# Staging the shifted layer input in a private arena tile before the GpSimd high/low split

A Trainium2 kernel in raw Bass, reviewed for correctness before it was run.

## The reference

~~~python
import numpy as np
import jax
import jax.numpy as jnp
def _softmax(x, axis=-1):
    return jax.nn.softmax(x, axis=axis)
def _gelu(x):
    return jax.nn.gelu(x, approximate=True)
def _silu(x):
    return jax.nn.silu(x)
def _sigmoid(x):
    return jax.nn.sigmoid(x)
def _layernorm(x, axis=-1, eps=1e-05):
    m = jnp.mean(x, axis=axis, keepdims=True)
    v = jnp.var(x, axis=axis, keepdims=True)
    return (x - m) / jnp.sqrt(v + eps)
def _scatter_add(tgt, idx, src, axis=0):
    return tgt.at[idx].add(src)
def _segment_sum(src, seg, n):
    return jax.ops.segment_sum(src, seg, n)
kernel_name = 'mk_macaron_d1_jaxref_r8_d94de5'
def setup_inputs(seed: int=0):
    np.random.seed(seed)
    _w = jnp.asarray
    def _L0_attn_setup():
        import jax, jax.numpy as jnp
        import numpy as np
        import math
        B, T, C = (2, 256, 128)
        NH = 16
        HD = C // NH
        def _rope_factor(T, d, dtype):
            theta = 1.0 / 10000.0 ** (2.0 * jnp.arange(0, d // 2, dtype=jnp.float32) / d)
            seq = jnp.arange(1, T + 1, dtype=jnp.float32)
            ang = jnp.einsum('n,d->nd', seq, theta)
            ang = jnp.concatenate([ang, ang], axis=-1)
            return (jnp.cos(ang) + jnp.sin(ang)).astype(dtype)
        key = jax.random.key(seed)
        ks = jax.random.split(key, 5)
        s = 0.02
        return {'x': jax.random.normal(ks[0], (B, T, C), dtype=jnp.float32), 'W_attn': jax.random.normal(ks[1], (3 * C, C), dtype=jnp.float32) * s, 'b_attn': jax.random.normal(ks[2], (3 * C,), dtype=jnp.float32) * s, 'W_proj': jax.random.normal(ks[3], (C, C), dtype=jnp.float32) * s, 'b_proj': jax.random.normal(ks[4], (C,), dtype=jnp.float32) * s}
    _L0_attn_in = _L0_attn_setup()
    def _L0_ffn_setup():
        import jax, jax.numpy as jnp
        import numpy as np
        DIM = 128
        DEPTH = 2
        HEADS = 8
        DIM_HEAD = 64
        WINDOW = 64
        INNER = HEADS * DIM_HEAD
        HID = int(DIM * 4 * 2 / 3)
        B, N = (2, 1024)
        QK_SCALE = 8.0
        def shift_token(t):
            t1, t2 = jnp.split(t, 2, axis=-1)
            t2 = jnp.pad(t2, ((0, 0), (1, 0), (0, 0)))[:, :-1]
            return jnp.concatenate([t1, t2], axis=-1)
        def l2norm(t):
            return t / jnp.clip(jnp.linalg.norm(t, axis=-1, keepdims=True), 1e-12)
        def rotate_half(x):
            x1, x2 = jnp.split(x, 2, axis=-1)
            return jnp.concatenate([-x2, x1], axis=-1)
        def rotary_xpos(q, k):
            n = q.shape[-2]
            half_idx = jnp.arange(0, DIM_HEAD, 2, dtype=jnp.float32)
            inv_freq = 1.0 / 10000.0 ** (half_idx / DIM_HEAD)
            t = jnp.arange(n, dtype=jnp.float32)
            freqs = t[:, None] * inv_freq[None, :]
            freqs = jnp.concatenate([freqs, freqs], axis=-1)
            base = (half_idx + 0.4 * DIM_HEAD) / (1.4 * DIM_HEAD)
            power = (t - n // 2) / float(WINDOW // 2)
            scale = base[None, :] ** power[:, None]
            scale = jnp.concatenate([scale, scale], axis=-1)
            cos, sin = (jnp.cos(freqs), jnp.sin(freqs))
            q = q * cos * scale + rotate_half(q) * sin * scale
            k = k * cos / scale + rotate_half(k) * sin / scale
            return (q, k)
        def local_attention(q, k, v):
            b, h, n, d = q.shape
            w = n // WINDOW
            bq = q.reshape(b, h, w, WINDOW, d) * QK_SCALE
            bk = k.reshape(b, h, w, WINDOW, d)
            bv = v.reshape(b, h, w, WINDOW, d)
            def look_around(t):
                p = jnp.pad(t, ((0, 0), (0, 0), (1, 0), (0, 0), (0, 0)))
                return jnp.concatenate([p[:, :, :w], p[:, :, 1:]], axis=3)
            bk, bv = (look_around(bk), look_around(bv))
            bt = jnp.arange(n).reshape(w, WINDOW)
            btp = jnp.pad(bt, ((1, 0), (0, 0)), constant_values=-1)
            btk = jnp.concatenate([btp[:w], btp[1:]], axis=1)
            sim = jnp.einsum('bhwid,bhwjd->bhwij', bq, bk)
            i = bt[:, :, None]
            j = btk[:, None, :]
            mask = (i < j) | (i > j + WINDOW) | (j == -1)
            sim = jnp.where(mask, -jnp.finfo(sim.dtype).max, sim)
            attn = jax.nn.softmax(sim, axis=-1)
            out = jnp.einsum('bhwij,bhwjd->bhwid', attn, bv)
            return out.reshape(b, h, n, d)
        def _layer(x, wqkv, qs, ksc, wo, lg, lb, w1, b1, w2, b2):
            b, n, _ = x.shape
            h = shift_token(x)
            qkv = h @ wqkv
            q, k, v = jnp.split(qkv, 3, axis=-1)
            to_heads = lambda t: t.reshape(b, n, HEADS, DIM_HEAD).transpose(0, 2, 1, 3)
            q, k, v = (to_heads(q), to_heads(k), to_heads(v))
            q = l2norm(q) * qs
            k = l2norm(k) * ksc
            q, k = rotary_xpos(q, k)
            o = local_attention(q, k, v)
            o = o.transpose(0, 2, 1, 3).reshape(b, n, INNER)
            x = x + o @ wo
            h = shift_token(x)
            mu = h.mean(-1, keepdims=True)
            var = h.var(-1, keepdims=True)
            h = (h - mu) / jnp.sqrt(var + 1e-05) * lg + lb
            h = h @ w1 + b1
            a, g = jnp.split(h, 2, axis=-1)
            h = a * jax.nn.gelu(g, approximate=False)
            x = x + h @ w2 + b2
            return x
        key = jax.random.key(seed)
        ks = jax.random.split(key, 6)
        return {'x': jax.random.normal(ks[0], (B, N, DIM), jnp.float32), 'wqkv': jax.random.normal(ks[1], (DEPTH, DIM, 3 * INNER), jnp.float32) * 0.02, 'q_scale': jnp.ones((DEPTH, DIM_HEAD), jnp.float32), 'k_scale': jnp.ones((DEPTH, DIM_HEAD), jnp.float32), 'wo': jax.random.normal(ks[2], (DEPTH, INNER, DIM), jnp.float32) * 0.02, 'ln_g': jnp.ones((DEPTH, DIM), jnp.float32), 'ln_b': jnp.zeros((DEPTH, DIM), jnp.float32), 'w1': jax.random.normal(ks[3], (DEPTH, DIM, 2 * HID), jnp.float32) * 0.02, 'b1': jnp.zeros((DEPTH, 2 * HID), jnp.float32), 'w2': jax.random.normal(ks[4], (DEPTH, HID, DIM), jnp.float32) * 0.02, 'b2': jnp.zeros((DEPTH, DIM), jnp.float32)}
    _L0_ffn_in = _L0_ffn_setup()
    _d = {'L0_attn_x': _L0_attn_in['x'], 'L0_attn_W_attn': _L0_attn_in['W_attn'], 'L0_attn_b_attn': _L0_attn_in['b_attn'], 'L0_attn_W_proj': _L0_attn_in['W_proj'], 'L0_attn_b_proj': _L0_attn_in['b_proj'], 'L0_ffn_wqkv': _L0_ffn_in['wqkv'], 'L0_ffn_q_scale': _L0_ffn_in['q_scale'], 'L0_ffn_k_scale': _L0_ffn_in['k_scale'], 'L0_ffn_wo': _L0_ffn_in['wo'], 'L0_ffn_ln_g': _L0_ffn_in['ln_g'], 'L0_ffn_ln_b': _L0_ffn_in['ln_b'], 'L0_ffn_w1': _L0_ffn_in['w1'], 'L0_ffn_b1': _L0_ffn_in['b1'], 'L0_ffn_w2': _L0_ffn_in['w2'], 'L0_ffn_b2': _L0_ffn_in['b2']}
    _x0 = _d['L0_attn_x']
    _d['L0_attn_x'] = jax.random.normal(jax.random.fold_in(jax.random.key(seed), 1), (4, 512, 128), dtype=_x0.dtype)
    del _x0
    return _d
def reference(L0_attn_x, L0_attn_W_attn, L0_attn_b_attn, L0_attn_W_proj, L0_attn_b_proj, L0_ffn_wqkv, L0_ffn_q_scale, L0_ffn_k_scale, L0_ffn_wo, L0_ffn_ln_g, L0_ffn_ln_b, L0_ffn_w1, L0_ffn_b1, L0_ffn_w2, L0_ffn_b2):
    def _L0_attn_ref(x, W_attn, b_attn, W_proj, b_proj):
        import jax, jax.numpy as jnp
        import numpy as np
        import math
        B, T, C = (2, 256, 128)
        NH = 16
        HD = C // NH
        def _rope_factor(T, d, dtype):
            theta = 1.0 / 10000.0 ** (2.0 * jnp.arange(0, d // 2, dtype=jnp.float32) / d)
            seq = jnp.arange(1, T + 1, dtype=jnp.float32)
            ang = jnp.einsum('n,d->nd', seq, theta)
            ang = jnp.concatenate([ang, ang], axis=-1)
            return (jnp.cos(ang) + jnp.sin(ang)).astype(dtype)
        Bs, Ts, Cs = x.shape
        qkv = x @ W_attn.T + b_attn
        q, k, v = jnp.split(qkv, 3, axis=-1)
        def to_heads(t):
            return t.reshape(Bs, Ts, NH, HD).transpose(0, 2, 1, 3)
        q, k, v = (to_heads(q), to_heads(k), to_heads(v))
        f = _rope_factor(Ts, HD, x.dtype)
        q = q * f
        k = k * f
        att = jnp.einsum('bhqd,bhkd->bhqk', q, k) * (1.0 / math.sqrt(HD))
        causal = jnp.tril(jnp.ones((Ts, Ts), dtype=bool))
        att = jnp.where(causal, att, jnp.finfo(att.dtype).min)
        att = jax.nn.softmax(att, axis=-1)
        y = jnp.einsum('bhqk,bhkd->bhqd', att, v)
        y = y.transpose(0, 2, 1, 3).reshape(Bs, Ts, Cs)
        y = y @ W_proj.T + b_proj
        return y
    def _L0_ffn_ref(x, wqkv, q_scale, k_scale, wo, ln_g, ln_b, w1, b1, w2, b2):
        import jax, jax.numpy as jnp
        import numpy as np
        DIM = 128
        DEPTH = 2
        HEADS = 8
        DIM_HEAD = 64
        WINDOW = 64
        INNER = HEADS * DIM_HEAD
        HID = int(DIM * 4 * 2 / 3)
        B, N = (2, 1024)
        QK_SCALE = 8.0
        def shift_token(t):
            t1, t2 = jnp.split(t, 2, axis=-1)
            t2 = jnp.pad(t2, ((0, 0), (1, 0), (0, 0)))[:, :-1]
            return jnp.concatenate([t1, t2], axis=-1)
        def l2norm(t):
            return t / jnp.clip(jnp.linalg.norm(t, axis=-1, keepdims=True), 1e-12)
        def rotate_half(x):
            x1, x2 = jnp.split(x, 2, axis=-1)
            return jnp.concatenate([-x2, x1], axis=-1)
        def rotary_xpos(q, k):
            n = q.shape[-2]
            half_idx = jnp.arange(0, DIM_HEAD, 2, dtype=jnp.float32)
            inv_freq = 1.0 / 10000.0 ** (half_idx / DIM_HEAD)
            t = jnp.arange(n, dtype=jnp.float32)
            freqs = t[:, None] * inv_freq[None, :]
            freqs = jnp.concatenate([freqs, freqs], axis=-1)
            base = (half_idx + 0.4 * DIM_HEAD) / (1.4 * DIM_HEAD)
            power = (t - n // 2) / float(WINDOW // 2)
            scale = base[None, :] ** power[:, None]
            scale = jnp.concatenate([scale, scale], axis=-1)
            cos, sin = (jnp.cos(freqs), jnp.sin(freqs))
            q = q * cos * scale + rotate_half(q) * sin * scale
            k = k * cos / scale + rotate_half(k) * sin / scale
            return (q, k)
        def local_attention(q, k, v):
            b, h, n, d = q.shape
            w = n // WINDOW
            bq = q.reshape(b, h, w, WINDOW, d) * QK_SCALE
            bk = k.reshape(b, h, w, WINDOW, d)
            bv = v.reshape(b, h, w, WINDOW, d)
            def look_around(t):
                p = jnp.pad(t, ((0, 0), (0, 0), (1, 0), (0, 0), (0, 0)))
                return jnp.concatenate([p[:, :, :w], p[:, :, 1:]], axis=3)
            bk, bv = (look_around(bk), look_around(bv))
            bt = jnp.arange(n).reshape(w, WINDOW)
            btp = jnp.pad(bt, ((1, 0), (0, 0)), constant_values=-1)
            btk = jnp.concatenate([btp[:w], btp[1:]], axis=1)
            sim = jnp.einsum('bhwid,bhwjd->bhwij', bq, bk)
            i = bt[:, :, None]
            j = btk[:, None, :]
            mask = (i < j) | (i > j + WINDOW) | (j == -1)
            sim = jnp.where(mask, -jnp.finfo(sim.dtype).max, sim)
            attn = jax.nn.softmax(sim, axis=-1)
            out = jnp.einsum('bhwij,bhwjd->bhwid', attn, bv)
            return out.reshape(b, h, n, d)
        def _layer(x, wqkv, qs, ksc, wo, lg, lb, w1, b1, w2, b2):
            b, n, _ = x.shape
            h = shift_token(x)
            qkv = h @ wqkv
            q, k, v = jnp.split(qkv, 3, axis=-1)
            to_heads = lambda t: t.reshape(b, n, HEADS, DIM_HEAD).transpose(0, 2, 1, 3)
            q, k, v = (to_heads(q), to_heads(k), to_heads(v))
            q = l2norm(q) * qs
            k = l2norm(k) * ksc
            q, k = rotary_xpos(q, k)
            o = local_attention(q, k, v)
            o = o.transpose(0, 2, 1, 3).reshape(b, n, INNER)
            x = x + o @ wo
            h = shift_token(x)
            mu = h.mean(-1, keepdims=True)
            var = h.var(-1, keepdims=True)
            h = (h - mu) / jnp.sqrt(var + 1e-05) * lg + lb
            h = h @ w1 + b1
            a, g = jnp.split(h, 2, axis=-1)
            h = a * jax.nn.gelu(g, approximate=False)
            x = x + h @ w2 + b2
            return x
        for l in range(DEPTH):
            x = _layer(x, wqkv[l], q_scale[l], k_scale[l], wo[l], ln_g[l], ln_b[l], w1[l], b1[l], w2[l], b2[l])
        return x
    x = L0_attn_x
    x = x + 0.5 * _L0_ffn_ref(_layernorm(x, axis=-1), L0_ffn_wqkv, L0_ffn_q_scale, L0_ffn_k_scale, L0_ffn_wo, L0_ffn_ln_g, L0_ffn_ln_b, L0_ffn_w1, L0_ffn_b1, L0_ffn_w2, L0_ffn_b2)
    x = x + _L0_attn_ref(_layernorm(x, axis=-1), L0_attn_W_attn, L0_attn_b_attn, L0_attn_W_proj, L0_attn_b_proj)
    x = x + 0.5 * _L0_ffn_ref(_layernorm(x, axis=-1), L0_ffn_wqkv, L0_ffn_q_scale, L0_ffn_k_scale, L0_ffn_wo, L0_ffn_ln_g, L0_ffn_ln_b, L0_ffn_w1, L0_ffn_b1, L0_ffn_w2, L0_ffn_b2)
    return x
_drawn_inputs = setup_inputs
def setup_inputs(seed=0):
    import zlib
    import numpy as np
    out = dict(_drawn_inputs(seed))
    spreads = {'L0_ffn_q_scale': (1.0, 0.6),
     'L0_ffn_k_scale': (1.0, 0.6),
     'L0_ffn_ln_g': (1.0, 0.6),
     'L0_ffn_ln_b': (0.0, 0.8),
     'L0_ffn_b1': (0.0, 0.8),
     'L0_ffn_b2': (0.0, 0.1)}
    factors = {'L0_attn_W_attn': 8.0,
     'L0_attn_b_attn': 8.0,
     'L0_attn_W_proj': 8.0,
     'L0_attn_b_proj': 12.327,
     'L0_ffn_wqkv': 3.174,
     'L0_ffn_wo': 3.167,
     'L0_ffn_w1': 5.295,
     'L0_ffn_w2': 5.209}
    for name, (base, spread) in spreads.items():
        noise = np.random.default_rng([zlib.crc32(name.encode()), seed]).standard_normal(out[name].shape)
        drawn = base * np.exp(spread * noise) if base else spread * noise
        out[name] = jnp.asarray(drawn.astype(out[name].dtype))
    for name, factor in factors.items():
        out[name] = (out[name] * factor).astype(out[name].dtype)
    return out
~~~

## The kernel before

This version passed the check below.

Parts that the change does not touch are left out, as marked.

~~~python
import math
import concourse.bass as bass
from concourse import mybir
from contextlib import ExitStack
import numpy as np
BATCH, SEQ, DIM = 4, 512, 128
HEADS, DH, WIN = 8, 64, 64
INNER = HEADS * DH
LAYERS = 2
HID = int(DIM * 4 * 2 / 3)
TILES = SEQ // 128
HB = [114, 114, HID - 228]
HO = [0, 114, 228]
NH, HD = 16, DIM // 16
BIG = -1e30
ARENA = 27216
C_ID, C_CEN, C_ONE, C_F = 0, 128, 256, 384
C_KEPT = C_F + 2 * SEQ
C_MF, C_MS, C_CS, C_CT = (C_KEPT + 128 * i for i in range(4))
C_COS = C_KEPT + 512
C_SIN = C_COS + 2 * SEQ // 2
C_ALL = C_SIN + 2 * SEQ // 2
V_B1, V_B2, V_G, V_B, V_Q, V_V, V_P, V_O = 0, 12, 14, 16, 18, 20, 21, 22
def b1_column(l, a, m):
    return V_B1 + 4 * m + 2 * l + a
def constants():
    c = np.zeros((128, C_ALL), np.float32)
    i = np.arange(128)
    c[:, C_ID:C_ID + 128] = np.eye(128)
    c[:, C_CEN:C_CEN + 128] = np.eye(128) - 1.0 / 128
    c[:, C_ONE:C_ONE + 128] = 1.0 / 128
    q, col = i[:64, None], i[None, :]
    first = np.where(col < 64, col <= q, col >= q + 64)
    second = (col >= q) & (col <= q + 64)
    start = first & (col < 64)
    c[:, C_MS:C_MS + 128] = np.where(np.concatenate([first, second]), 0, BIG)
    c[:, C_MF:C_MF + 128] = np.where(np.concatenate([start, second]), 0, BIG)
    c[:, C_CS:C_CS + 128] = np.where(i[None, :] <= i[:, None], 0, BIG)
    c[:, C_CT:C_CT + 128] = np.where(i[None, :] >= i[:, None], 0, BIG)
    half = np.arange(0, DH, 2, dtype=np.float32)
    inv = (np.float32(1.0) / np.float32(10000.0) ** (half / np.float32(DH))).astype(np.float32)
    t = np.arange(SEQ, dtype=np.float32)
    fr = (t[:, None] * inv[None, :]).astype(np.float32)
    fr = np.concatenate([fr, fr], -1).astype(np.float64)
    base = ((half + 0.4 * DH) / (1.4 * DH)).astype(np.float32).astype(np.float64)
    sc = base[None, :] ** ((t.astype(np.float64) - SEQ // 2) / float(WIN // 2))[:, None]
    sc = np.concatenate([sc, sc], -1)
    sign = np.where(np.arange(DH) < DH // 2, -1.0, 1.0)
    for h, (s, g) in enumerate(((sc, 8.0), (1 / sc, 1.0))):
        cos = np.cos(fr) * s * g * 256.0
        sin = np.sin(fr) * s * g * 256.0 * sign
        for j in range(TILES):
            o = j * 128 + h * DH
            c[:, C_COS + o:C_COS + o + DH] = cos[j * 128:(j + 1) * 128]
            c[:, C_SIN + o:C_SIN + o + DH] = sin[j * 128:(j + 1) * 128]
    th = (1.0 / 10000.0 ** (2.0 * np.arange(0, HD // 2, dtype=np.float32) / HD)).astype(np.float32)
    ang = (np.arange(1, SEQ + 1, dtype=np.float32)[:, None] * th[None, :]).astype(np.float32)
    ang = np.concatenate([ang, ang], -1).astype(np.float64)
    f = np.repeat((np.cos(ang) + np.sin(ang)).T, NH, axis=0)
    c[:, C_F:C_F + SEQ] = f / math.sqrt(HD)
    c[:, C_F + SEQ:C_KEPT] = f
    return c
def macaron(nc, x, W_attn, b_attn, W_proj, b_proj, wqkv, q_scale, k_scale, wo, ln_g, ln_b,
            w1, b1, w2, b2, cst, out):
    F, BF = mybir.dt.float32, mybir.dt.bfloat16
    FR = mybir.dt.float32r
    ALU, ACT, AX = mybir.AluOpType, mybir.ActivationFunctionType, mybir.AxisListType.X
    ctx = ExitStack()
    with ctx:
        def sb(name, shape, dt=F):
            return ctx.enter_context(nc.sbuf_tensor(name, shape, dt))
        def sem(name):
            return ctx.enter_context(nc.semaphore(name))
        PS = ctx.enter_context(nc.psum_tensor("PS", [128, 8, 512], F))
        qk_ps = PS[:, 0:2, :].rearrange("p a n -> p (a n)")
        v_ps = PS[:, 2, :]
        sc_ps = PS[:, 3:5, :].rearrange("p a n -> p (a n)")
        tr_ps = PS[:, 5:7, :].rearrange("p a n -> p (a n)")
        o_ps = PS[:, 7, :]
        C = sb("C", [128, C_KEPT])
        ident, centre, mean = C[:, 0:128], C[:, 128:256], C[:, 256:384]
        cb = sb("cb", [128, 5, 128], BF)
        identb, mask_start, mask_inner, mask_qk, mask_kq = (cb[:, i, :] for i in range(5))
        cc = sb("cc", [128, 2])
        xT = sb("xT", [128, BATCH, SEQ])
        yT = sb("yT", [128, BATCH, SEQ + 2])
        zT = sb("zT", [128, BATCH, SEQ + 2])
        wqkv_s = sb("wqkv_s", [128, LAYERS, 3 * INNER])
        wq_low = sb("wq_low", [128, LAYERS, 3 * INNER])
        h_in = sb("h_in", [128, 2, 2, 128])
        wo_s = sb("wo_s", [128, LAYERS, 4, DIM])
        w1_s = sb("w1_s", [128, LAYERS, 2 * HID])
        w2_s = sb("w2_s", [128, LAYERS, 3, DIM])
        vecs = sb("vecs", [128, 23])
        qks = sb("qks", [128, LAYERS, 2, DH])
        cosT = sb("cosT", [128, LAYERS, TILES, 2, DH])
        sinT = sb("sinT", [128, LAYERS, TILES, 2, DH])
        wqkT = sb("wqkT", [128, 3, DIM])
        wpT = sb("wpT", [128, DIM])
        hn = sb("hn", [128, SEQ])
        hc = sb("hc", [128, SEQ])
        nsq = sb("nsq", [128, BATCH, SEQ])
        rstd = sb("rstd", [128, BATCH, SEQ])
        arena = sb("arena", [128, ARENA])
        at = [0]
        def carve(*shape):
            n = int(np.prod(shape))
            v = arena[:, at[0]:at[0] + n]
            at[0] += n
            if len(shape) == 2:
                v = v.rearrange("p (a b) -> p a b", a=shape[0])
            if len(shape) == 3:
                v = v.rearrange("p (a b c) -> p a b c", a=shape[0], b=shape[1])
            if len(shape) == 4:
                v = v.rearrange("p (a b c d) -> p a b c d", a=shape[0], b=shape[1], c=shape[2])
            return v
        sq = carve(1024)
        nrm = carve(3, 16)
        rn = carve(16)
        qn = carve(1024)
        rs = carve(1024)
        rc = carve(1024)
        qr = carve(1024)
        qz = carve(HEADS, 128)
        kT = carve(2, 4, 128)
        v_s = carve(4, INNER)
        vm = carve(2, INNER)
        p_s = carve(2, HEADS, 128)
        nmax = carve(2, HEADS)
        den = carve(2, HEADS)
        rden = carve(2, HEADS)
        pT = carve(HEADS, 128)
        oT = carve(4, 128)
        u_s = carve(3, SEQ)
        layer_words = at[0]
        at[0] = 0
        V_SLOT = TILES * NH * (HD + 1) + 32
        stacks_1 = carve(2 * NH * SEQ // 2 + V_SLOT)
        pe_s = carve(6, 1280)
        mx = carve(4, 16)
        mres = carve(128)
        mpart = carve(3 * 64)
        osb = carve(SEQ)
        rec = carve(TILES, 4)
        ytok = carve(TILES, DIM)
        yaT = carve(SEQ)
        beyond = max(layer_words, at[0])
        at[0] = beyond
        stacks_0 = carve(2 * NH * SEQ // 2 + V_SLOT)
        assert at[0] <= ARENA
        def stack(k, i):
            n = NH * SEQ // 2
            return (stacks_0, stacks_1)[k][:, i * n:(i + 1) * n]
        def v_slot(k):
            return (stacks_0, stacks_1)[k][:, NH * SEQ:]
        def v_heads(k):
            return v_slot(k)[:, 0:TILES * NH * (HD + 1)].rearrange("p (t h d) -> p t h d", t=TILES, h=NH)
        qstb, kstb = ([stack(k, i).bitcast(BF).rearrange("p (h t) -> p h t", h=NH) for k in range(2)]
                      for i in range(2))
        qkf = rstd[:, 1:3, :]
        partb = nsq[:, 1:4, :].bitcast(BF).rearrange("p i (c t) -> p i c t", c=2)
        mpartb = mpart.bitcast(BF).rearrange("p (i t) -> p i t", i=3)
        xin = arena[:, 0:2048].rearrange("p (n f) -> p n f", f=DIM)
        otok = arena[:, beyond:beyond + BATCH * SEQ].rearrange("p (b n) -> p b n", b=BATCH)
        rows = arena[0:22, beyond + 512:beyond + 640]
        wq_in = arena[:, beyond + 3584:beyond + 6656].rearrange("p (l n) -> p l n", l=LAYERS)
        wa = arena[:, beyond:beyond + 512].rearrange("p (n f) -> p n f", f=DIM)
        CS = arena[:, beyond + 1024:beyond + 1024 + C_ALL - C_KEPT]
        scr = nc.dram_tensor("scr", (3, 2, 128, SEQ), BF, kind="Internal").ap()
        scrm = nc.dram_tensor("scrm", (3, NH, TILES, 128), BF, kind="Internal").ap()
        x_loaded = sem("x_loaded")
        first_loaded = sem("first_loaded")
        rest_loaded = sem("rest_loaded")
        rows_loaded = sem("rows_loaded")
        rows_zero = sem("rows_zero")
        vecs_ps = sem("vecs_ps")
        vecs_done = sem("vecs_done")
        masks_done = sem("masks_done")
        xt_ps = sem("xt_ps")
        scaled = sem("scaled")
        tables_done = sem("tables_done")
        folded = sem("folded")
        w_ps = sem("w_ps")
        w_done = sem("w_done")
        bias_ps = sem("bias_ps")
        eps_set = sem("eps_set")
        zeroed = sem("zeroed")
        hi_done = sem("hi_done")
        h_ready = sem("h_ready")
        w_hi = sem("w_hi")
        w_split = sem("w_split")
        w_again = sem("w_again")
        qkv_done = sem("qkv_done")
        sq_done = sem("sq_done")
        v_ready = sem("v_ready")
        ss_done = sem("ss_done")
        ssc_done = sem("ssc_done")
        lnq_done = sem("lnq_done")
        r_done = sem("r_done")
        qn_done = sem("qn_done")
        rots_done = sem("rots_done")
        rotc_done = sem("rotc_done")
        qr_done = sem("qr_done")
        kr_done = sem("kr_done")
        qktr_done = sem("qktr_done")
        qzhi_done = sem("qzhi_done")
        qzlo_done = sem("qzlo_done")
        kt_done = sem("kt_done")
        sc_done = sem("sc_done")
        max_done = sem("max_done")
        exp_done = sem("exp_done")
        rden_done = sem("rden_done")
        pn_done = sem("pn_done")
        pttr_done = sem("pttr_done")
        pta_done = sem("pta_done")
        ptd_done = sem("ptd_done")
        pv_done = sem("pv_done")
        oev_done = sem("oev_done")
        wo_done = sem("wo_done")
        z_done = sem("z_done")
        vm_done = sem("vm_done")
        cen_done = sem("cen_done")
        hc_done = sem("hc_done")
        csq_done = sem("csq_done")
        var_done = sem("var_done")
        lnr_done = sem("lnr_done")
        rstd_done = sem("rstd_done")
        hn_done = sem("hn_done")
        g_done = sem("g_done")
        gl_done = sem("gl_done")
        a_done = sem("a_done")
        u_done = sem("u_done")
        w2_done = sem("w2_done")
        y_ready = sem("y_ready")
        x_ready = sem("x_ready")
        out_ps = sem("out_ps")
        out_sb = sem("out_sb")
        stored = sem("stored")
        stack_rows = sem("stack_rows")
        m_qk = sem("m_qk")
        m_v = sem("m_v")
        m_vp = sem("m_vp")
        m_f = sem("m_f")
        m_p1 = sem("m_p1")
        m_r1 = sem("m_r1")
        m_p2 = sem("m_p2")
        m_p3 = sem("m_p3")
        m_sav = sem("m_sav")
        m_stk = sem("m_stk")
        m_s = sem("m_s")
        m_max = sem("m_max")
        m_t = sem("m_t")
        m_m1 = sem("m_m1")
        m_m2 = sem("m_m2")
        m_m3 = sem("m_m3")
        m_m4 = sem("m_m4")
        m_msav = sem("m_msav")
        m_st = sem("m_st")
        m_exp = sem("m_exp")
        m_pv = sem("m_pv")
        m_osb = sem("m_osb")
        m_ot = sem("m_ot")
        m_rec = sem("m_rec")
        m_yt = sem("m_yt")
        m_ytt = sem("m_ytt")
        m_ya = sem("m_ya")
        m_pr = sem("m_pr")
        m_hc = sem("m_hc")
        max_stacked = [sem(f"max_stacked{g}") for g in range(4)]
        def y_count(L, b):
            return (L + L // 2) * 4 + b + 1
        def y_after(L, b):
            return (L + 1 + L // 2) * 4 + b + 1
        def tile(L, b, j, back):
            while j < back:
                if isinstance(b, int) and b == 0:
                    if L % 2 == 0:
                        return None
                    L, b = L - 1, BATCH
                b, back = b - 1, back - 4
            return L, b, j - back
        def stages(L, b, j, live):
            return [(L, b, j) if live else None] + [tile(L, b, j, k) if live or j < k else None
                                                   for k in range(1, 5)]
        def late(t, n):
            return not isinstance(t[1], int) or num(t) >= n
        def num(t):
            L, b, j = t
            return 16 * L + 4 * b + j
        def norm_index(L, b):
            if L == 1 and isinstance(b, int) and b == BATCH - 1:
                return 12
            return (4 + 4 * L + b) if L < 2 else (SECOND_NORM + 4 + 4 * (L - 2) + b)
        def mid_norm(n):
            return 12 + n if n else 11
        SECOND_NORM = 16
        CENTRE_BANK, VARIANCE_BANK = (3, 4, 5, 6), (0, 1, 2, 7)
        PAIRS, LAG = 8 * BATCH, 4
        def slots(r):
            work = [None, None, None]
            if r % 2 == 0:
                if 1 <= r // 2 <= 4 * BATCH:
                    work[0] = ("max", r // 2 - 1)
                if r >= LAG + 2:
                    work[1:] = [("pv", (r - LAG - 2) // 2), ("o", (r - LAG - 2) // 2)]
            else:
                b = r // 8
                if r % 8 == 1 and b + 1 < BATCH:
                    work = [("centre", b + 1), ("variance", b + 1), ("q", b + 1)]
                if r % 8 == 3 and b + 1 < BATCH:
                    work = [("k", b + 1), None, None]
                if r % 8 == 5 and b >= 1:
                    work = [("y", b - 1), ("project", b - 1), None]
                if r % 8 == 7 and b + 1 < BATCH:
                    work = [("v", b + 1), None, None]
            return work
        ROUNDS = PAIRS + LAG
        TAIL = [("pv", 4 * BATCH - 1), ("o", 4 * BATCH - 1), ("y", BATCH - 1), ("project", BATCH - 1)]
        USES = [w for r in range(ROUNDS) for w in slots(r) if w is not None] + TAIL
        def bank_of(what, n):
            early = {"centre": 0, "variance": 1, "q": 0, "k": 1, "v": 2}
            return PS[:, early[what] if n == 0 and what in early else 7, :]
        def freed(what, n):
            return {"centre": (m_hc, n + 1), "variance": (lnr_done, mid_norm(n) + 1),
                    "q": (m_f, 2 * n + 1), "k": (m_f, 2 * n + 2), "v": (m_vp, n + 1),
                    "max": (m_m2, n + 1), "pv": (m_osb, n + 1), "o": (m_yt, n + 1),
                    "y": (m_ya, n + 1), "project": (x_ready, 4 + n + 1)}[what]
        def s_units(n):
            h = 2 * (n % 8)
            return [[(0, h, 3)], [(0, h, 2), (384, h, 0)], [(0, h + 1, 3)],
                    [(0, h + 1, 2), (384, h + 1, 0)], [(0, h, 1), (256, h + 1, 1)]]
        def st_units(n):
            h = 2 * (n % 8)
            return [[(0, 0, h, 0), (1, 0, h, 1), (1, 384, h, 3)],
                    [(2, 0, h + 1, 0), (3, 0, h + 1, 1), (3, 384, h + 1, 3)],
                    [(4, 0, h, 2), (4, 256, h + 1, 2)]]
        block = ctx.enter_context(nc.Block())
        load_x, load_first, load_rest = [], [], []
        load_x.append((C[:, 0:C_F], cst[:, 0:C_F]))
        for i in range(BATCH * TILES):
            load_x.append((xin[:, i, :], x[i // TILES, 128 * (i % TILES):128 * (i % TILES) + 128, :]))
        load_first.append((wq_in[:, 0, :], wqkv[0]))
        load_first.append((CS, cst[:, C_KEPT:]))
# ... lines 344 to 413 left out
        def _(pe):
            mm, tr = nc.tensor.matmul, nc.tensor.transpose
            def q_product(t):
                (L, b, j), n = t, num(t)
                pe.wait_ge(h_ready, n + 1)
                if isinstance(b, int) and n in (0, 16, 32):
                    pe.wait_ge(w_split, n // 16 + 1)
# ... lines 421 to 424 left out
            def split_product(out, L, j, c):
                hi, lo = (h_in[:, j % 2, i, :].bitcast(FR) for i in range(2))
                w_hi, w_lo = (w[:, L % 2, 512 * c:512 * c + 512].bitcast(FR) for w in (wqkv_s, wq_low))
                mm(out, hi, w_hi, start=True, stop=False)
                mm(out, hi, w_lo, start=False, stop=False)
                return mm(out, lo, w_hi, start=False, stop=True)
            def kv_products(t):
                L, b, j = t
# ... lines 433 to 733 left out
        def _(act):
            A = nc.scalar.activation
# ... lines 736 to 954 left out
        def _(dve):
            V = nc.vector
# ... lines 957 to 1031 left out
            def residual(t):
                (L, b, j), n = t, num(t)
                dve.wait_ge(wo_done, n + 1)
                lo, up = slice(128 * j, 128 * j + 128), slice(128 * j + 1, 128 * j + 129)
                V.tensor_tensor(zT[0:64, b, lo], o_ps[0:64, 0:128], yT[0:64, b, lo], ALU.add)
                V.tensor_tensor(zT[64:128, b, up], o_ps[64:128, 0:128], yT[64:128, b, up],
                                ALU.add).then_inc(z_done, 1)
# ... lines 1039 to 1061 left out
            def block_norm(q, b):
# ... lines 1063 to 1067 left out
                dve.wait_ge(hn_done, q + 1)
                V.engine_nop().then_inc(y_ready, 1)
            def tables(l):
                for j in range(TILES):
# ... lines 1072 to 1078 left out
            def split_w(l):
                V.tensor_copy(wqkv_s[:, l, :].bitcast(FR), wq_in[:, l, :]).then_inc(w_hi, 1)
                dve.wait_ge(w_hi, l + 1)
                V.tensor_tensor(wq_low[:, l, :].bitcast(FR), wq_in[:, l, :], wqkv_s[:, l, :],
                                ALU.subtract).then_inc(w_split, 1)
            def masks():
                V.tensor_copy(cb[:, 0, :], ident)
# ... lines 1086 to 1117 left out
                    rotate(t1)
                if mlp_due:
                    mlp_copy(t4)
                if t3 is not None and not mlp_due:
                    pt_evict(t3)
                if t1 is not None:
                    rotated_rest(t1)
                if t3 is not None and mlp_due:
                    pt_evict(t3)
                if t4 is not None and not mlp_due:
                    residual(t4)
                if t2 is not None:
                    copy_v(t2)
                if t2 is not None:
                    reciprocal(t2)
                if t1 is not None:
                    q_lower(t1)
                if mlp_due:
                    mlp_norm(t4)
                if t0 is not None:
                    sum_squares(t0)
                if t0 is not None:
                    normalise(t0)
                if mlp_due:
                    mlp(t4)
            def add_half(b, k):
                dve.wait_ge(y_ready, y_after(2 * k + 1, b))
                V.scalar_tensor_tensor(xT[0:64, b, :], yT[0:64, b, 0:SEQ], 0.5, xT[0:64, b, :],
                                       ALU.mult, ALU.add)
                V.scalar_tensor_tensor(xT[64:128, b, :], yT[64:128, b, 1:SEQ + 1], 0.5, xT[64:128, b, :],
                                       ALU.mult, ALU.add).then_inc(x_ready, 1)
            def slot(what, n):
                bank, g = bank_of(what, n), n % 4
                if what == "variance":
                    q = mid_norm(n)
                    dve.wait_ge(rstd_done, q + 1)
                    if n:
                        dve.wait_ge(m_v, n)
                    V.tensor_tensor(hn[:, :], hc[:, :], rstd[:, 0, :], ALU.mult).then_inc(hn_done, 1)
                if what in ("q", "k"):
                    c = 0 if what == "q" else 1
                    dve.wait_ge(m_qk, 2 * n + c + 1)
                    if n:
                        dve.wait_ge(m_p3, n)
                    V.scalar_tensor_tensor(qkf[:, c, :], bank, vecs[:, V_Q + c:V_Q + c + 1],
                                           C[:, C_F + c * SEQ:C_F + (c + 1) * SEQ], ALU.add,
                                           ALU.mult).then_inc(m_f, 1)
                if what == "max":
                    t = bank[0:16, 0:128]
                    dve.wait_ge(m_t, n + 1)
                    if n:
                        dve.wait_ge(m_msav, 16 * n)
                    V.tensor_scalar(mpartb[0:16, 0, :], t, -1.0, None, ALU.mult).then_inc(m_m1, 1)
                    dve.wait_ge(m_m1, n + 1)
                    V.scalar_tensor_tensor(mres[0:16, :], t, -1.0, mpartb[0:16, 0, :], ALU.mult,
                                           ALU.subtract).then_inc(m_m2, 1)
                    dve.wait_ge(m_m2, n + 1)
                    V.tensor_copy(mpartb[0:16, 1, :], mres[0:16, :]).then_inc(m_m3, 1)
                    dve.wait_ge(m_m3, n + 1)
                    V.tensor_tensor(mpartb[0:16, 2, :], mres[0:16, :], mpartb[0:16, 1, :],
                                    ALU.subtract).then_inc(m_m4, 1)
                if what == "o":
                    dve.wait_ge(m_ot, n + 1)
                    o = bank.rearrange("p (q j e) -> p q j e", q=TILES, j=4)
                    r4 = rec.rearrange("p q (j o) -> p q j o", o=1)
                    if n:
                        dve.wait_ge(m_yt, n)
                    V.reciprocal(r4, o[:, :, :, HD:HD + 1]).then_inc(m_rec, 1)
                    dve.wait_ge(m_rec, n + 1)
                    if g == 0 and n:
                        dve.wait_ge(m_ytt, n // 4)
                    V.tensor_tensor(ytok[:, :, 32 * g:32 * g + 32].rearrange("p q (j e) -> p q j e", j=4),
                                    o[:, :, :, 0:HD], r4.broadcast_to((128, TILES, 4, HD)),
                                    ALU.mult).then_inc(m_yt, 1)
                if what == "project":
                    dve.wait_ge(m_pr, n + 1)
                    V.scalar_tensor_tensor(xT[:, n, :], bank, vecs[:, V_O:V_O + 1], xT[:, n, :],
                                           ALU.add, ALU.add).then_inc(x_ready, 1)
            def max_unit(n, i):
                u, g, c = 5 * n + i, n // 2 % 4, 8 * (n % 2)
                bank, m = PS[:, 5 + u % 2, :], mx[:, g, :]
                dve.wait_ge(m_s, u + 1)
                if i == 0 and n >= 8:
                    dve.wait_ge(m_t, n // 2 - 3)
                if i in (0, 2):
                    o = c + 4 * (i // 2) + 3
                    last = V.reduce_max(m[:, o:o + 1], bank, AX)
                elif i in (1, 3):
                    o = c + 4 * (i // 2)
                    V.reduce_max(m[:, o + 2:o + 3], bank[:, 0:384], AX)
                    last = V.reduce_max(m[:, o:o + 1], bank[:, 384:512], AX)
                else:
                    last = V.reduce_max(m[:, c + 1:c + 6:4], bank.rearrange("p (a n) -> p a n", a=2), AX)
                last.then_inc(m_max, 1)
            def drain(block_no, j):
                if j == 0:
                    for b in range(3):
                        add_half(b, block_no)
                if block_no == 0 and j == 3:
                    for what in ("variance", "q", "k"):
                        slot(what, 0)
                    dve.wait_ge(m_v, 1)
            def layers(block_no):
                for L in (2 * block_no, 2 * block_no + 1):
                    for j in range(4):
                        step(L, 0, j)
                        if L == 0 and j == 1:
                            weights()
                    if L == 0:
                        tables(1)
                        dve.wait_ge(rest_loaded, 16 * len(load_rest))
                        split_w(1)
                    with dve.Fori(1, BATCH) as b:
                        for j in range(4):
                            step(L, b, j)
                for j in range(4):
                    drain(block_no, j)
                    step(L, BATCH, j, live=False)
            V.memset(rows[:, :], 0.0).then_inc(rows_zero, 1)
            V.memset(cc[:, 0:1], 1e-5)
            for b in range(BATCH):
                V.memset(yT[64:128, b, 0:1], 0.0)
                last = V.memset(zT[64:128, b, 0:1], 0.0)
            last.then_inc(eps_set, 1)
            for b in range(BATCH):
                dve.wait_ge(xt_ps, b + 1)
                V.tensor_copy(xT[:, b, :], PS[:, VARIANCE_BANK[b], :]).then_inc(x_ready, 1)
            dve.wait_ge(first_loaded, 16 * len(load_first))
            split_w(0)
            block_norm(0, 0)
            layers(0)
            add_half(3, 0)
            for r in range(ROUNDS):
                work = slots(r)
                for i in range(5):
                    if r < PAIRS:
                        max_unit(r, i)
                    if i < 3 and work[i] is not None and work[i][0] != "o":
                        slot(*work[i])
                if work[2] is not None and work[2][0] == "o":
                    slot(*work[2])
            slot(*TAIL[1])
            slot(*TAIL[3])
            block_norm(SECOND_NORM, 0)
            layers(1)
            add_half(3, 1)
        @block.gpsimd
        def _(pool):
            P = nc.gpsimd
            def shifted_input(t):
                (L, b, j), n = t, num(t)
                hi, lo, y = h_in[:, j % 2, 0, :], h_in[:, j % 2, 1, :], yT[:, b, 128 * j:128 * j + 128]
                pool.wait_ge(y_ready, y_count(L, b))
                if late(t, 2):
                    pool.wait_ge(qkv_done, n - 1)
                P.tensor_copy(hi.bitcast(FR), y).then_inc(hi_done, 1)
                pool.wait_ge(hi_done, n + 1)
                P.engine_nop()
                P.tensor_tensor(lo.bitcast(FR), y, hi, ALU.subtract).then_inc(h_ready, 1)
            def sine_part(t):
                (L, b, j), n = t, num(t)
                k = j % 2
                pool.wait_ge(qn_done, n + 1)
                if isinstance(b, int) and n in (0, 16):
                    pool.wait_ge(tables_done, L + 1)
                if late(t, 1):
                    pool.wait_ge(qr_done, n)
                    pool.wait_ge(kr_done, n)
                for c in (1, 0):
                    src = qn[:, 512 * c:512 * c + 512]
                    base = src.offset
                    swapped = bass.AP(src.tensor, base + 32, [list(src.ap[0]), [64, HEADS], [-32, 2], [1, 32]])
                    last = P.tensor_tensor(
                        rs[:, 512 * c:512 * c + 512].rearrange("p (h a d) -> p h a d", h=HEADS, a=2),
                        swapped,
                        sinT[:, L % 2, j, c, :].rearrange("p (o a d) -> p o a d", o=1, a=2)
                        .broadcast_to((128, HEADS, 2, 32)), ALU.mult)
                last.then_inc(rots_done, 1)
            def rotated_q(t):
                n, k = num(t), t[2] % 2
                pool.wait_ge(rotc_done, n + 1)
                pool.wait_ge(rots_done, n + 1)
                if late(t, 1):
                    pool.wait_ge(qktr_done, n)
                P.tensor_tensor(qr[:, 0:256], rc[:, 0:256], rs[:, 0:256],
                                ALU.add).then_inc(qr_done, 1)
            def normalise(t):
                n, k = num(t), t[2] % 2
                pool.wait_ge(rden_done, n + 1)
                P.tensor_tensor(p_s[:, k, :, :], p_s[:, k, :, :],
                                rden[:, k, :].rearrange("p (h o) -> p h o", o=1).broadcast_to((128, HEADS, 128)),
                                ALU.mult).then_inc(pn_done, 1)
            def step(L, b, j, live=True):
                t0, t1, t2, t3, t4 = stages(L, b, j, live)
                if t0 is not None:
                    shifted_input(t0)
                if t1 is not None:
                    sine_part(t1)
                    rotated_q(t1)
                if t2 is not None:
                    normalise(t2)
            def set_slot(k):
                P.memset(stack(k, 0)[64:96, :], 0.0)
                P.memset(kstb[k][64:96, :, :], 1.0).then_inc(stack_rows, 1)
                pool.wait_ge(stack_rows, k + 1)
                P.memset(v_slot(k)[:, TILES * NH * (HD + 1):], 0.0)
                P.memset(v_heads(k)[:, :, :, HD:HD + 1], 1.0).then_inc(zeroed, 1)
            def zero_layers():
                P.memset(qz, 0.0)
                P.memset(kT, 0.0)
                P.memset(v_s[:, 3, :], 0.0).then_inc(zeroed, 1)
            def drain(block_no, j):
                if block_no == 0 and j == 0:
                    pool.wait_ge(pn_done, 16 * 2 - 2)
                    pool.wait_ge(qkv_done, 16 * 2)
                    set_slot(0)
            def layers(block_no):
                for L in (2 * block_no, 2 * block_no + 1):
                    for j in range(4):
                        step(L, 0, j)
                    with pool.Fori(1, BATCH) as b:
                        for j in range(4):
                            step(L, b, j)
                for j in range(4):
                    drain(block_no, j)
                    step(L, BATCH, j, live=False)
            pool.wait_ge(rows_zero, 1)
            with nc.allow_non_contiguous_dma("256 biases, reordered"):
                for dst, src in load_rows:
                    pool.dma_start(dst, src).then_inc(rows_loaded, 16)
            zero_layers()
            layers(0)
            def parts(b):
                pool.wait_ge(m_p1, b + 1)
                P.tensor_tensor(qkf, qkf, partb[:, 0, :, :], ALU.subtract).then_inc(m_r1, 1)
                pool.wait_ge(m_p2, b + 1)
                P.tensor_tensor(partb[:, 2, :, :], qkf, partb[:, 1, :, :], ALU.subtract).then_inc(m_p3, 1)
            parts(0)
            pool.wait_ge(x_ready, 8)
            pool.wait_ge(m_p3, 1)
            set_slot(1)
            for b in range(1, BATCH):
                parts(b)
            pool.wait_ge(w_again, 16 * LAYERS)
            P.tensor_tensor(wq_low[:, :, :].bitcast(FR), wq_in, wqkv_s[:, :, :], ALU.subtract).then_inc(w_split, 1)
            pool.wait_ge(m_pv, 4 * BATCH)
            zero_layers()
            layers(1)
_INS = ['L0_attn_x', 'L0_attn_W_attn', 'L0_attn_b_attn', 'L0_attn_W_proj', 'L0_attn_b_proj',
        'L0_ffn_wqkv', 'L0_ffn_q_scale', 'L0_ffn_k_scale', 'L0_ffn_wo', 'L0_ffn_ln_g', 'L0_ffn_ln_b',
        'L0_ffn_w1', 'L0_ffn_b1', 'L0_ffn_w2', 'L0_ffn_b2']
def kernel(**inputs):
    import numpy as _np
    import concourse.bacc as _bacc
    from concourse import mybir as _mybir
    from concourse.bass_utils import run_bass_kernel_spmd as _run
    nc = _bacc.Bacc("TRN2", target_bir_lowering=False, num_devices=1)
    arrays, args = {}, []
    for name in _INS:
        a = _np.ascontiguousarray(inputs[name])
        arrays[f"in_{name}_dram"] = a
        args.append(nc.dram_tensor(f"in_{name}_dram", a.shape, _mybir.dt.from_np(a.dtype), kind="ExternalInput").ap())
    c = constants()
    arrays["constants_dram"] = c
    args.append(nc.dram_tensor("constants_dram", c.shape, _mybir.dt.float32, kind="ExternalInput").ap())
    args.append(nc.dram_tensor("out_0_dram", (BATCH, SEQ, DIM), _mybir.dt.float32, kind="ExternalOutput").ap())
    macaron(nc, *args)
    r = _run(nc, [arrays], core_ids=[0])
    return r.results[0]["out_0_dram"]
~~~

## The change

The GpSimd engine splits each 128-token slice of `yT` into a float32r high part and a low remainder for the three-term QKV product. This version reads the slice once, at its loop-dependent address, into a fixed tile `h_tile`. Both halves are then derived from that copy. A new semaphore `h_copied` orders the copy before the rounding, and the spacer instruction before the subtraction goes away because that instruction now has only fixed addresses.

~~~diff
--- before.py
+++ after.py
@@ -113,8 +113,9 @@
                 v = v.rearrange("p (a b c) -> p a b c", a=shape[0], b=shape[1])
             if len(shape) == 4:
                 v = v.rearrange("p (a b c d) -> p a b c d", a=shape[0], b=shape[1], c=shape[2])
             return v
+        h_tile = carve(128)
         sq = carve(1024)
         nrm = carve(3, 16)
         rn = carve(16)
         qn = carve(1024)
@@ -184,8 +185,9 @@
         w_done = sem("w_done")
         bias_ps = sem("bias_ps")
         eps_set = sem("eps_set")
         zeroed = sem("zeroed")
+        h_copied = sem("h_copied")
         hi_done = sem("hi_done")
         h_ready = sem("h_ready")
         w_hi = sem("w_hi")
         w_split = sem("w_split")
@@ -1269,12 +1271,13 @@
                 hi, lo, y = h_in[:, j % 2, 0, :], h_in[:, j % 2, 1, :], yT[:, b, 128 * j:128 * j + 128]
                 pool.wait_ge(y_ready, y_count(L, b))
                 if late(t, 2):
                     pool.wait_ge(qkv_done, n - 1)
-                P.tensor_copy(hi.bitcast(FR), y).then_inc(hi_done, 1)
+                P.tensor_copy(h_tile, y).then_inc(h_copied, 1)
+                pool.wait_ge(h_copied, n + 1)
+                P.tensor_copy(hi.bitcast(FR), h_tile).then_inc(hi_done, 1)
                 pool.wait_ge(hi_done, n + 1)
-                P.engine_nop()
-                P.tensor_tensor(lo.bitcast(FR), y, hi, ALU.subtract).then_inc(h_ready, 1)
+                P.tensor_tensor(lo.bitcast(FR), h_tile, hi, ALU.subtract).then_inc(h_ready, 1)
             def sine_part(t):
                 (L, b, j), n = t, num(t)
                 k = j % 2
                 pool.wait_ge(qn_done, n + 1)
~~~

## The check

The check is the build for the chip, then a run in the instruction-level simulator with its race detector on. The run must end, and the outputs must be finite and agree with the reference within bounds. The ways it can end:

A. it passes
B. a data race: two accesses to the same memory (SBUF, PSUM or DRAM) that nothing orders, a PSUM bank conflict among them
C. a semaphore race: a wait that different increments can meet, or an increment or clear that is not ordered with a wait and can change what the wait sees
D. deadlock or hang: instructions wait on each other for ever, whether the build finds the cycle, the simulator stops, or the run times out
E. NaN or inf turns up in an output or on the way
F. wrong values: finite, but they differ from the reference by more than the check allows
G. a read of memory that was never written or still holds another tile's data, or an access out of bounds
H. the build refuses the kernel: no space, an operand or instruction that the hardware rules do not allow, or a check of the builder such as low-precision accumulation
I. the chip stops the program with an error

## The review, before the run

**Space and layout.** `h_tile = carve(128)` moves every layer buffer up 128 words.
- `layer_words` goes from 15472 to 15600. The mixer carve ends at 18416, so `beyond` is unchanged and `stacks_0` still ends at 27216 = `ARENA`.
- The shift is 512 bytes, so alignment holds. `swapped` takes its base from `src.offset`.
- About 103 semaphores are in use, below the 256 on the core, of which some are reserved.

**Overlaps after the shift.**
- `h_tile` lies on `xin[:, 0, :]`. Its first write waits `y_ready` ≥ 1, which DVE raises only after `dve.wait_ge(xt_ps, b + 1)` for all four batches. Safe.
- `h_tile` also lies on `stack(1, 0)`. `set_slot(1)` follows `pool.wait_ge(x_ready, 8)`, so layer work is over. The write at n=32 follows `pool.wait_ge(m_pv, 4 * BATCH)`, so all mixer matmuls that read `stack(1, 0)` are over.
- `qz` is now 5312:6336, `kT` 6336:7360, `v_s` 7360:9408 and `u_s` 14064:15600. They meet the same `stacks_1` and `pe_s` slots that gated them before, except that `v_s[2]` now reaches 96 words into `pe_s` slot 0. The later-read `v_s[3]` already shared that slot.
- `mx` and everything after it start at 16480, clear of the layers.

**Read after write.**
- Copy to rounding: `pool.wait_ge(h_copied, n + 1)`.
- Rounding to subtraction: `pool.wait_ge(hi_done, n + 1)`.
- Each semaphore gets one increment per tile, 64 in all, from Pool alone. Neither a deadlock nor an ambiguous wait arises.
- Removing `P.engine_nop()` loses no increment, and the semaphore wait remains.

**`h_in` reuse.** It is still double-buffered by `j % 2`. `qkv_done` ≥ n-1 covers tile n-2, as before.

**`h_tile` reuse (least trusted).** There is one copy of the tile, not two. Tile n's `P.tensor_copy(h_tile, y)` overwrites what tile n-1's `P.tensor_tensor(lo.bitcast(FR), h_tile, hi, ALU.subtract)` reads. The natural guard is `h_ready` ≥ n, and it is absent. `qkv_done` ≥ n-1 proves only that tile n-2 was consumed.

In steady state another wait closes this by accident. Step n-1 issues the subtraction for n-1, then `sine_part(n-2)`. `rotated_q(n-2)` then waits `rots_done` ≥ n-1, which comes from a Pool instruction issued after that subtraction. The next copy follows that wait.

At the start of each block it does not close. For n=0, `t1` and `t2` are None, so step 0 ends with the subtraction. At n=1:
- `y_count(0,0)` is 1 and already satisfied;
- `late(t, 2)` is false;
- the copy into `h_tile` is therefore issued straight behind the subtraction that reads it, with no semaphore between.

The same happens at n=33. `tile` returns None for L=2, b=0, and `qkv_done` ≥ 32 was already true from the first block.

On silicon each Q7 core works through its own 16 partitions in order, so the values would probably survive. The question is whether the race detector accepts same-engine program order for a write after a read. The rest of the kernel does not rely on it. Pool waits on its own `qr_done` before overwriting `rs`, and DVE waits on its own `m_yt` before overwriting `rec`. If the detector orders an engine's accesses only by observed completion, tile 1 is reported. If it lets an in-order engine write after its own read, nothing is left to fail.

**Numerics.** `h_tile` is a float32 copy of all 128 partitions, so hi and lo hold the same values as before. Nothing is read unwritten, and no new source of NaN appears.

Chances: A 43, B 49, C 2, D 1, E 1, F 1, G 1, H 1, I 1.

Forecast: B

## The result

The version failed with a data race.

~~~text
RaceCondition: Single-core race (core 0)
WRITE(arena) without proper synchronization with prior op READ(arena) which is Pool instruction #21, but this WRITE is only synchronized with Pool instructions through #19.
Prior Instruction I-9601 :  PL TensorTensor wait:S[hi_done]>=1 out=[dt.float32r@h_in_set+128:[[512, 128], [1, 128]]] in=[dt.float32@arena_set:[[27216, 128], [1, 128]], dt.float32@h_in_set:[[512, 128], [1, 128]]] op=AluOpType.subtract  update:S[h_ready]++1
Current Instruction I-9603 :  PL TensorCopy wait:S[y_ready]>=1 out=[dt.float32@arena_set:[[27216, 128], [1, 128]]] in=[dt.float32@yT_set+128:[[2056, 128], [1, 128]]]  update:S[h_copied]++1
~~~

## The repair

A later version passed the same check. Against the failing version:

~~~diff
--- before.py
+++ after.py
@@ -1264,23 +1264,25 @@
             layers(1)
             add_half(3, 1)
         @block.gpsimd
         def _(pool):
             P = nc.gpsimd
             def shifted_input(t):
                 (L, b, j), n = t, num(t)
                 hi, lo, y = h_in[:, j % 2, 0, :], h_in[:, j % 2, 1, :], yT[:, b, 128 * j:128 * j + 128]
                 pool.wait_ge(y_ready, y_count(L, b))
+                if late(t, 1):
+                    pool.wait_ge(h_ready, n)
+                P.tensor_copy(h_tile, y).then_inc(h_copied, 1)
                 if late(t, 2):
                     pool.wait_ge(qkv_done, n - 1)
-                P.tensor_copy(h_tile, y).then_inc(h_copied, 1)
+                P.tensor_copy(hi.bitcast(FR), y).then_inc(hi_done, 1)
                 pool.wait_ge(h_copied, n + 1)
-                P.tensor_copy(hi.bitcast(FR), h_tile).then_inc(hi_done, 1)
                 pool.wait_ge(hi_done, n + 1)
                 P.tensor_tensor(lo.bitcast(FR), h_tile, hi, ALU.subtract).then_inc(h_ready, 1)
             def sine_part(t):
                 (L, b, j), n = t, num(t)
                 k = j % 2
                 pool.wait_ge(qn_done, n + 1)
                 if isinstance(b, int) and n in (0, 16):
                     pool.wait_ge(tables_done, L + 1)
                 if late(t, 1):
~~~

## Why

**What raced.** The change gave GpSimd one staging tile, `h_tile = carve(128)`, the first carve of the arena. Each tile's `shifted_input` writes it with `P.tensor_copy(h_tile, y).then_inc(h_copied, 1)`. It is read for the last time in `P.tensor_tensor(lo.bitcast(FR), h_tile, hi, ALU.subtract).then_inc(h_ready, 1)`. The next tile's copy overwrites the same 128 words, and no wait on `h_ready` stands in Pool before that copy.

**Which trip the tool reports.** The prior instruction waits `S[hi_done]>=1`. The code has `pool.wait_ge(hi_done, n + 1)`, so n = 0. It reads arena at offset 0, which is `h_tile`.

The current instruction reads `yT_set+128` and waits `S[y_ready]>=1`. `y_count(L, b)` equals 1 only at L = 0, b = 0, and offset 128 is then j = 1, so n = 1. The pair is tile 0's subtraction and tile 1's copy.

**Why nothing orders them.**
- At L = 0, b = 0, j = 0, `tile` returns None for every earlier stage, so Pool's step ends with the subtraction.
- At n = 1, `pool.wait_ge(y_ready, y_count(L, b))` asks for 1, a count already awaited for n = 0.
- `late(t, 2)` is false, so there is no `qkv_done` wait.
- `hi_done` and `h_copied` cover the two copies of tile 0, not the subtraction.

The detector therefore sees the write ordered only "through #19" while the reader is #21. Which instruction #20 is cannot be counted from the log.

**Other trips, by reading (not run).** From n = 2 on within a block, the previous step ran `sine_part` and `rotated_q`. The wait on `rots_done` there names a Pool instruction issued after the last subtraction, so the copy is ordered by accident. n = 33 has the same opening as n = 1: `tile` again returns None at L = 2, b = 0, j = 0, and `qkv_done` ≥ 32 reaches only tile 31. The run stopped at the first report, so it does not show n = 33.

Before the change the subtraction read `y` directly, so Pool had no single staging tile to reuse. `h_in` was, and still is, split by `j % 2` and guarded by `qkv_done`.

**The repair.** The cure is
`if late(t, 1):`
`pool.wait_ge(h_ready, n)`
ahead of the copy. `h_ready` rises once per tile, by the subtraction itself, so count n means the subtraction of tile n-1 has completed. It covers every n ≥ 1, the loop trips (where `late` is true) and n = 33 included. It is a real order from the reader's completion to the writer, not a way around the checker.

The rest of the repair has no part in this race. The `h_tile` copy moved above the `qkv_done` wait, which still stands before the write to `h_in`. The rounding copy now reads `y` again instead of `h_tile`. That read was not the reported one, because `hi_done` already covered it. A version with only the added wait was not run; by the argument above it removes the reported pair.

The removed `P.engine_nop()` stood between the rounding and the subtraction of the same tile, so it could not have ordered this pair.

**Not settled.** The log does not show whether any value would have been wrong.

## On a chip

Probably no harm: the Trainium skill's GPSIMD page says each Q7 core serves its own 16 partitions and starts the next instruction as soon as it has finished its share of the current one. Here the late write and the early read fall on the same partitions. This rests on that page and the access patterns; no chip run is shown.

## The review in hindsight

The forecast was right. The deciding step was asking what proves the last reader done: "The natural guard is `h_ready` ≥ n, and it is absent." The review then separated the steady state, where "another wait closes this by accident", from the first two steps of a block. It named n = 1, and the message confirms that trip through `S[hi_done]>=1` and `yT_set+128`.

It kept 43 for a pass because it was unsure whether the detector accepts program order on one engine. Its own evidence already leaned the other way. The passing kernel waits on an engine's own semaphore before such overwrites, as with `pool.wait_ge(qr_done, n)` before `rs` is written again, where `qr_done` is raised by Pool itself. That leaves a narrow margin, not a wrong step.

## What to carry to other kernels

When a change puts a single staging buffer between a producer and a consumer on the same engine, find the wait that proves the last reader done before the next write. In this check, program order on Pool did not count as one. Trace the pipeline's first trips separately: a wait belonging to another stage can order the steady state and be missing while that stage is still empty. A guard written for a double-buffered neighbour, here `qkv_done` at n-1, reaches back two tiles and does not protect a buffer with one copy.
